# A change to a kernel

A Trainium2 kernel in raw Bass. Each change is traced through the code before it is run; then its result is given, and at the end why.

## The inputs

From the reference program:

~~~python
kernel_name = 'mk_conv_seq_d1_conv_nchw256_175c51'
_drawn_inputs = setup_inputs
def setup_inputs(seed: int = 0):
    np.random.seed(seed)
    _w = jnp.asarray
    def _rec_inputs():
        import jax
        import jax.numpy as jnp
        _gk = jax.random.key(seed)
        x = 7.22e-05 + 1 * jax.random.normal(jax.random.fold_in(_gk, 1), (8, 256, 64, 64), jnp.float32)
        return x
    x = _rec_inputs()
    def _L0_conv_setup():
        import jax, jax.numpy as jnp
        import numpy as np
        from jax import lax
        C = 256
        BN_EPS = 1e-05
        key = jax.random.key(seed)
        ks = jax.random.split(key, 8)
        N, H, W = (8, 64, 64)
        x = jax.random.normal(ks[0], (N, C, H, W), dtype=jnp.float32)
        wh = jax.random.normal(ks[1], (C, C), dtype=jnp.float32) * 0.02
        bh = jnp.zeros((C,), dtype=jnp.float32)
        ww = jax.random.normal(ks[2], (C, C), dtype=jnp.float32) * 0.02
        bw = jnp.zeros((C,), dtype=jnp.float32)
        conv_k = jax.random.normal(ks[3], (C, C, 3, 3), dtype=jnp.float32) * 0.02
        bn_w = jnp.ones((C,), dtype=jnp.float32)
        bn_b = jnp.zeros((C,), dtype=jnp.float32)
        bn_mean = jnp.zeros((C,), dtype=jnp.float32)
        bn_var = jnp.ones((C,), dtype=jnp.float32)
        gamma = jax.random.uniform(ks[4], (1,), dtype=jnp.float32)
        return {'x': x, 'wh': wh, 'bh': bh, 'ww': ww, 'bw': bw, 'conv_k': conv_k, 'bn_w': bn_w, 'bn_b': bn_b, 'bn_mean': bn_mean, 'bn_var': bn_var, 'gamma': gamma}
    _L0_conv_all = _L0_conv_setup()
    _L0_conv_in = {k: v for k, v in _L0_conv_all.items() if k in ('wh', 'bh', 'ww', 'bw', 'conv_k', 'bn_w', 'bn_b', 'bn_mean', 'bn_var', 'gamma', )}
    del _L0_conv_all
    return {
        "x": x,
        "L0_conv_wh": _L0_conv_in["wh"],
        "L0_conv_bh": _L0_conv_in["bh"],
        "L0_conv_ww": _L0_conv_in["ww"],
        "L0_conv_bw": _L0_conv_in["bw"],
        "L0_conv_conv_k": _L0_conv_in["conv_k"],
        "L0_conv_bn_w": _L0_conv_in["bn_w"],
        "L0_conv_bn_b": _L0_conv_in["bn_b"],
        "L0_conv_bn_mean": _L0_conv_in["bn_mean"],
        "L0_conv_bn_var": _L0_conv_in["bn_var"],
        "L0_conv_gamma": _L0_conv_in["gamma"],
    }
def setup_inputs(seed=0):
    import zlib
    import numpy as np
    out = dict(_drawn_inputs(seed))
    spreads = {'L0_conv_bh': (0.0, 0.703),
     'L0_conv_bw': (0.0, 0.629),
     'L0_conv_bn_w': (1.0, 0.2),
     'L0_conv_bn_b': (0.0, 0.1),
     'L0_conv_bn_mean': (0.0, 0.1),
     'L0_conv_bn_var': (1.0, 0.2)}
    factors = {'L0_conv_wh': 8.0, 'L0_conv_ww': 8.0}
    for name, (base, spread) in spreads.items():
        noise = np.random.default_rng([zlib.crc32(name.encode()), seed]).standard_normal(out[name].shape)
        drawn = base * np.exp(spread * noise) if base else spread * noise
        out[name] = jnp.asarray(drawn.astype(out[name].dtype))
    for name, factor in factors.items():
        out[name] = (out[name] * factor).astype(out[name].dtype)
    return out
~~~

## The kernel

This version passes the check below.

~~~python
from contextlib import ExitStack
import concourse.bass as bass
from concourse import mybir
F32 = mybir.dt.float32
F32R = mybir.dt.float32r
ALU = mybir.AluOpType
ACT = mybir.ActivationFunctionType
AX = mybir.AxisListType
P = 128
N, C, H, W = 8, 256, 64, 64
CT = C // P
UPG = 4
ROWS = 2 * UPG
GROUPS = H // ROWS
DIR_UNITS = UPG * GROUPS
IMG_UNITS = 2 * DIR_UNITS
COMPS = 4
KW = 3
PAIRS = ROWS // 2
WP = W + 2
STEPS = 4
IMG_STEPS = STEPS * GROUPS
DMA = 16
CONV_BANKS = 2
FREE = 1
SMALL_LOADS = 6
BN_EPS = 1e-5
STEP_COMPS = ((1, 2), (0, 3))
def build(nc, x, wh_t, bh, ww_t, bw, conv_t, bn_params, gamma, out):
    ctx = ExitStack()
    with ctx:
        def sb(name, shape, dt=F32, stack=ctx):
            return stack.enter_context(nc.sbuf_tensor(name, shape, dt))
        def sem(name):
            return ctx.enter_context(nc.semaphore(name))
        image = sb("image", [P, CT, H + 2, W])
        rows = sb("rows", [P, 2, CT, ROWS, W])
        y_hi = sb("y_hi", [P, 2, N, C], F32R)
        y_lo = sb("y_lo", [P, 2, N, C], F32R)
        w_hi = sb("w_hi", [P, CT, COMPS, KW, C], F32R)
        w_lo = sb("w_lo", [P, CT, COMPS, KW, C], F32R)
        st_hl = sb("st_hl", [P, UPG, 2, CT, 2, H])
        st_x = sb("st_x", [P, UPG, 2, CT, H + 1])
        xt_sb = sb("xt_sb", [P, 2, 2, C], F32R)
        probs = sb("probs", [P, 2, CT, C])
        probs_t = sb("probs_t", [P, 4, CT, C])
        neg_max = sb("neg_max", [P, 4, CT])
        rcp = sb("rcp", [P, 2, 2 * CT])
        attn = sb("attn", [P, 2, 2 * CT, H])
        comp = sb("comp", [P, COMPS, CT, PAIRS, W])
        m1 = sb("m1", [P, PAIRS, W])
        m12_sum = sb("m12_sum", [P, PAIRS, W])
        m12_dif = sb("m12_dif", [P, PAIRS, W])
        y_rows = sb("y_rows", [P, PAIRS, 2, W])
        out_sb = sb("out_sb", [P, CT, ROWS, W])
        zero = sb("zero", [P, 2 * CT])
        ident = sb("ident", [P, P])
        gam = sb("gam", [P, 1])
        bn = sb("bn", [P, 4, CT])
        bn_t = sb("bn_t", [P, 6, CT])
        bn_scale = sb("bn_scale", [P, CT])
        bn_bias = sb("bn_bias", [P, CT])
        with ExitStack() as early:
            conv_raw = sb("conv_raw", [P, CT, 3, KW * C], stack=early)
            proj = sb("proj", [P, 2, CT, C], stack=early)
            proj_b = sb("proj_b", [P, 2, C], stack=early)
            sums = sb("sums", [P, 2, CT, N, H], stack=early)
        v_hi = sb("v_hi", [P, 2, COMPS, CT, PAIRS, WP], F32R)
        v_lo = sb("v_lo", [P, 2, COMPS, CT, PAIRS, WP], F32R)
        def ps(name, shape):
            return ctx.enter_context(nc.psum_tensor(name, shape, F32))
        xt_ps = ps("xt_ps", [P, 2, C])
        scores = ps("scores", [P, 2, CT, C])
        pt_ps = ps("pt_ps", [P, 2, CT, C])
        prod = ps("prod", [P, 512])
        conv_ps = ps("conv_ps", [P, 2, 2, PAIRS, W])
        prod_v = prod[:, 0:2 * CT * (H + 1)].rearrange("p (k h) -> p k h", h=H + 1)
        weights_in, small_in, sums_in0, sums_in1 = (sem(s) for s in ("weights_in", "small_in", "sums_in0", "sums_in1"))
        image_in = sem("image_in")
        rows_in = [sem("rows_in0"), sem("rows_in1")]
        ident_ready, pads_ready, ones_ready = sem("ident_ready"), sem("pads_ready"), sem("ones_ready")
        summed, sums_twice, y_psum, y_ready = sem("summed"), sem("sums_twice"), sem("y_psum"), sem("y_ready")
        w_chain, w_ready = sem("w_chain"), sem("w_ready")
        bn_chain, bn_root, bn_ready = sem("bn_chain"), sem("bn_root"), sem("bn_ready")
        v_pads_ready = sem("v_pads_ready")
        x_staged, hi_staged, staged = sem("x_staged"), sem("hi_staged"), sem("staged")
        xt_done, xt_copied = sem("xt_done"), sem("xt_copied")
        scored, max_done, exp_done = sem("scored"), sem("max_done"), sem("exp_done")
        pt_done = sem("pt_done")
        pt_copied = [sem("pt_copied0"), sem("pt_copied1")]
        prod_done, rcp_done, normed, added = sem("prod_done"), sem("rcp_done"), sem("normed"), sem("added")
        comp_done, v_hi_done, v_lo_done = sem("comp_done"), sem("v_hi_done"), sem("v_lo_done")
        conv_done, m1_done, half_done, conv_taken = sem("conv_done"), sem("m1_done"), sem("half_done"), sem("conv_taken")
        relu_done = sem("relu_done")
        stored = [sem("stored0"), sem("stored1")]
        def by_tile(ap):
            return ap.rearrange("(t p) h w -> p t h w", p=P)
        block = ctx.enter_context(nc.Block())
        @block.sync
        def _(sp):
            for s in (image_in, *stored):
                sp.sem_inc(s, FREE)
            sp.dma_start(conv_raw[:], conv_t.rearrange("(t p) kh m -> p t kh m", p=P)).then_inc(weights_in, DMA)
            for d, w_ap in enumerate((wh_t, ww_t)):
                sp.dma_start(proj[:, d], w_ap.rearrange("(t p) c -> p t c", p=P)).then_inc(small_in, DMA)
            for d, b_ap in enumerate((bh, bw)):
                sp.dma_start(proj_b[:, d], b_ap.partition_broadcast(P)).then_inc(small_in, DMA)
            sp.dma_start(bn[:], bn_params).then_inc(small_in, DMA)
            sp.dma_start(gam[:], gamma.partition_broadcast(P)).then_inc(small_in, DMA)
            for i in range(N):
                for t in range(CT):
                    if i:
                        sp.wait_ge(summed, 2 * (CT * (i - 1) + t) + 2)
                    sp.dma_start(image[:, t, 1:H + 1, :], x[N - 1 - i].rearrange("(t p) h w -> t p h w", p=P)[t]) \
                        .then_inc((sums_in0, sums_in1)[t], DMA)
            def load_rows(n, g):
                sp.dma_start(rows[:, g % 2], by_tile(x[n])[:, :, ROWS * g:ROWS * g + ROWS, :]).then_inc(rows_in[g % 2], DMA)
            def one_image(n, last):
                for g in range(2):
                    if not (isinstance(n, int) and n == 0):
                        sp.wait_ge(x_staged, IMG_UNITS * n)
                    load_rows(n, g)
                for g in range(GROUPS + 2):
                    if g + 2 < GROUPS:
                        sp.wait_ge(x_staged, IMG_UNITS * n + DIR_UNITS + UPG * (g + 1))
                        load_rows(n, g + 2)
                    loads = [g - 2] if 2 <= g < GROUPS else [GROUPS - 2, GROUPS - 1] if g == GROUPS else []
                    if loads and not last:
                        c = min(g - 1, GROUPS - 1)
                        sp.wait_ge(comp_done, COMPS * (GROUPS * n + c + 1))
                        for k in loads:
                            sp.dma_start(image[:, :, 1 + ROWS * k:1 + ROWS * (k + 1), :],
                                         by_tile(x[n + 1])[:, :, ROWS * k:ROWS * (k + 1), :]).then_inc(image_in, DMA)
                    if g >= 2:
                        for m in range(CT):
                            sp.wait_ge(relu_done, FREE + CT * (GROUPS * n + g - 2) + m + 1)
                            sp.dma_start(by_tile(out[n])[:, m, ROWS * (g - 2):ROWS * (g - 1), :], out_sb[:, m]) \
                                .then_inc(stored[m], DMA)
            one_image(0, False)
            with sp.Fori(1, N - 1) as n:
                one_image(n, False)
            one_image(N - 1, True)
            for m in range(CT):
                sp.wait_ge(stored[m], FREE + DMA * N * GROUPS)
        @block.gpsimd
        def _(pool):
            pool.sem_inc(v_lo_done, FREE)
            nc.gpsimd.memset(ident[:], 0.0).then_inc(w_chain, 1)
            pool.wait_ge(w_chain, 1)
            nc.gpsimd.affine_select(out=ident[:], in_=ident[:], compare_op=ALU.not_equal, fill=1.0, base=0,
                                    pattern=[[-1, P]], channel_multiplier=1).then_inc(ident_ready, 1)
            nc.gpsimd.memset(image[:, :, 0, :], 0.0)
            nc.gpsimd.memset(image[:, :, H + 1, :], 0.0).then_inc(pads_ready, 1)
            nc.gpsimd.memset(st_x[:, :, :, :, H:H + 1].rearrange("p u j t o -> p (u j t) o"), 1.0)
            ones = nc.gpsimd.memset(zero[:], 0.0)
            ones.then_inc(ones_ready, 1)
            pool.wait_ge(weights_in, DMA)
            count = [1]
            def link(ins):
                count[0] += 1
                ins.then_inc(w_chain, 1)
                pool.wait_ge(w_chain, count[0])
            def split_weights(t, c, w):
                hi, lo = (a[:, t, c].rearrange("p k c -> p (k c)") for a in (w_hi, w_lo))
                link(nc.gpsimd.tensor_scalar(hi, w, 1.0, 0.0, ALU.mult, ALU.add))
                return nc.gpsimd.tensor_tensor(lo, w, hi.bitcast(F32), ALU.subtract)
            for t in range(CT):
                g0, g1, g2 = (conv_raw[:, t, k] for k in range(3))
                split_weights(t, 0, g0)
                link(split_weights(t, 3, g2))
                link(nc.gpsimd.tensor_tensor(g0, g0, g2, ALU.add))
                link(nc.gpsimd.tensor_scalar(g0, g0, 0.5, 0.0, ALU.mult, ALU.add))
                link(nc.gpsimd.tensor_scalar(g1, g1, 0.5, 0.0, ALU.mult, ALU.add))
                link(nc.gpsimd.tensor_tensor(g2, g0, g1, ALU.subtract))
                split_weights(t, 2, g2)
                link(nc.gpsimd.tensor_tensor(g0, g0, g1, ALU.add))
                last = split_weights(t, 1, g0)
            last.then_inc(w_ready, 1)
            def split(u, p, start=False):
                pool.wait_ge(x_staged, u + 1)
                if not start:
                    pool.wait_ge(xt_done, u - UPG + 1)
                whole = st_x[:, p].rearrange("p j t h -> p (j t) h")[:, :, 0:H]
                parts = st_hl[:, p].rearrange("p j t a h -> p (j t) a h")
                nc.gpsimd.tensor_tensor(parts[:, :, 0].bitcast(F32R), whole, zero[:].unsqueeze(2).broadcast_to([P, 2 * CT, H]),
                                        ALU.add).then_inc(hi_staged, 1)
                pool.wait_ge(hi_staged, u + 1)
                nc.gpsimd.tensor_tensor(parts[:, :, 1], whole, parts[:, :, 0], ALU.subtract).then_inc(staged, 1)
            def add(u, s, dst):
                pool.wait_ge(normed, u + 1)
                a = attn[:, s].rearrange("p (j t) h -> p j t h", j=2)
                for j in range(2):
                    ins = nc.gpsimd.tensor_tensor(dst[:, j], dst[:, j], a[:, j], ALU.add)
                ins.then_inc(added, 1)
            def add_cols(u, s, w0):
                add(u, s, image[:, :, 1:H + 1, bass.ds(w0, 2)].rearrange("p t h j -> p j t h"))
            def add_rows(u, s, r0):
                add(u, s, image[:, :, bass.ds(r0 + 1, 2), :].rearrange("p t j w -> p j t w"))
            def lo_parts(before, s):
                for i in range(COMPS):
                    pool.wait_ge(v_hi_done, before + i + 1)
                    nc.gpsimd.tensor_tensor(v_lo[:, s, i, :, :, 1:W + 1], comp[:, i],
                                            v_hi[:, s, i, :, :, 1:W + 1].bitcast(F32), ALU.subtract).then_inc(v_lo_done, 1)
            pool.wait_ge(w_ready, 1)
            pool.wait_ge(summed, 2 * CT * N)
            pool.wait_ge(y_ready, 2 * N)
            for v in (v_hi, v_lo):
                vb = v[:].bitcast(F32).rearrange("p s i t r w -> p (s i t r) w")
                nc.gpsimd.memset(vb[:, :, 0:1], 0.0)
                pads = nc.gpsimd.memset(vb[:, :, WP - 1:WP], 0.0)
            pads.then_inc(v_pads_ready, 1)
            with pool.Fori(0, N) as n:
                u0 = IMG_UNITS * n
                v0 = u0 + DIR_UNITS
                chunks = GROUPS * n
                for p in range(UPG):
                    split(u0 + p, p, start=True)
                with pool.Fori(0, GROUPS) as g:
                    for p in range(UPG):
                        u = UPG * g + p
                        split(u0 + u + UPG, p)
                        add_cols(u0 + u, p % 2, 2 * u)
                def row_group(g, s, ahead=True, lo=True):
                    for p in range(UPG):
                        u = UPG * g + p
                        if ahead:
                            split(v0 + u + UPG, p)
                        add_rows(v0 + u, p % 2, 2 * u)
                        if p == 1 and lo:
                            lo_parts(COMPS * (chunks + g - 1), 1 - s)
                row_group(0, 0, lo=False)
                with pool.Fori(0, GROUPS // 2 - 1) as h:
                    row_group(2 * h + 1, 1)
                    row_group(2 * h + 2, 0)
                row_group(GROUPS - 1, 1, ahead=False)
                lo_parts(COMPS * (chunks + GROUPS - 1), (GROUPS - 1) % 2)
        @block.scalar
        def _(act):
            act.sem_inc(relu_done, FREE)
            act.wait_ge(bn_chain, 1)
            nc.scalar.activation(bn_t[:, 1], bn_t[:, 0], ACT.Sqrt).then_inc(bn_root, 1)
            act.wait_ge(summed, 2 * CT * N)
            for d in range(2):
                for i in range(N):
                    k = d * N + i
                    if k >= 2:
                        act.wait_ge(y_psum, k - 1)
                    nc.scalar.copy(probs[:, k % 2, :, 0:2 * H].rearrange("p t (a h) -> p t a h", a=2),
                                   sums[:, d, :, i].unsqueeze(2).broadcast_to([P, CT, 2, H])).then_inc(sums_twice, 1)
            def copy_xt(u, s, start=False):
                act.wait_ge(xt_done, u + 1)
                if not start:
                    act.wait_ge(scored, 2 * (u - 2) + 2)
                nc.scalar.copy(xt_sb[:, s], xt_ps[:]).then_inc(xt_copied, 1)
            def exp(b, j, slot, start=False):
                act.wait_ge(max_done, b + 1)
                if not start:
                    act.wait_ge(pt_done, b - 1)
                for t in range(CT):
                    ins = nc.scalar.activation(probs[:, j, t], scores[:, j, t], ACT.Exp, bias=neg_max[:, slot, t:t + 1])
                ins.then_inc(exp_done, 1)
            def stage(u, p, src, start=False):
                if not start:
                    act.wait_ge(prod_done, u - UPG + 1)
                nc.scalar.copy(st_x[:, p, :, :, 0:H], src).then_inc(x_staged, 1)
            def stage_cols(u, p, w0, start=False):
                stage(u, p, image[:, :, 1:H + 1, bass.ds(w0, 2)].rearrange("p t h j -> p j t h"), start)
            def stage_rows(u, p, s, loads):
                if p == 0:
                    act.wait_ge(rows_in[s], DMA * loads)
                stage(u, p, rows[:, s, :, 2 * p:2 * p + 2, :].rearrange("p t j w -> p j t w"))
            def copy_pt(u, p, start=False):
                act.wait_ge(pt_done, 2 * u + 1)
                if not start:
                    act.wait_ge(prod_done, u - 1)
                nc.scalar.copy(probs_t[:, 2 * (p % 2)], pt_ps[:, 0]).then_inc(pt_copied[0], 1)
            def unit(u, p, stage_ahead, first=False, last=False):
                start = first and p == 0
                if p % 2 == 0 and not start:
                    copy_pt(u - 1, p - 1, start=first)
                exp(2 * u, 0, 2 * (p % 2), start)
                if not (last and p == UPG - 1):
                    copy_xt(u + 1, (p + 1) % 2, start)
                stage_ahead(u + 2)
                exp(2 * u + 1, 1, 2 * (p % 2) + 1, start)
            def hi_parts(c, s):
                for i in range(COMPS):
                    act.wait_ge(comp_done, COMPS * c + i + 1)
                    nc.scalar.copy(v_hi[:, s, i, :, :, 1:W + 1], comp[:, i]).then_inc(v_hi_done, 1)
            def conv_step(c, q):
                m = q // 2
                if q % 2 == 0:
                    act.wait_ge(conv_done, STEPS * c + q + 1)
                    nc.scalar.copy(m1[:], conv_ps[:, 0, 0]).then_inc(m1_done, 1)
                else:
                    act.wait_ge(conv_taken, CONV_BANKS + STEPS * c + q + 1)
                    act.wait_ge(stored[m], FREE + DMA * c)
                    nc.scalar.activation(out_sb[:, m].rearrange("p (t r) w -> p t r w", r=2), y_rows[:], ACT.Relu,
                                         bias=bn_bias[:, m:m + 1], scale=bn_scale[:, m:m + 1]).then_inc(relu_done, 1)
            act.wait_ge(bn_ready, 1)
            act.wait_ge(v_pads_ready, 1)
            with act.Fori(0, N) as n:
                u0 = IMG_UNITS * n
                v0 = u0 + DIR_UNITS
                chunks = GROUPS * n
                loads = GROUPS // 2 * n
                act.wait_ge(image_in, FREE + DMA * GROUPS * n)
                for p in range(2):
                    stage_cols(u0 + p, p, 2 * p, start=True)
                copy_xt(u0, 0, start=True)
                def cols_ahead(p, w0, start=False):
                    return lambda u: stage_cols(u, (p + 2) % UPG, w0, start)
                def rows_ahead(p, s, loads):
                    return lambda u: stage_rows(u, (p + 2) % UPG, s, loads)
                for p in range(UPG):
                    unit(u0 + p, p, cols_ahead(p, 2 * (p + 2), start=p < 2), first=True)
                with act.Fori(1, GROUPS - 1) as g:
                    for p in range(UPG):
                        u = UPG * g + p
                        unit(u0 + u, p, cols_ahead(p, 2 * (u + 2)))
                for p in range(UPG):
                    u = DIR_UNITS - UPG + p
                    unit(u0 + u, p, cols_ahead(p, 2 * (u + 2)) if p < 2 else rows_ahead(p, 0, loads + 1))
                def row_group(g, s, next_loads, conv=True, split=True, last=False):
                    for p in range(UPG):
                        ahead = rows_ahead(p, s, None) if p < 2 else (lambda u: None) if last else rows_ahead(p, 1 - s, next_loads)
                        unit(v0 + UPG * g + p, p, ahead, last=last)
                        if conv:
                            conv_step(chunks + g - 2, p)
                    if split:
                        hi_parts(chunks + g - 1, 1 - s)
                row_group(0, 0, loads + 1, conv=False, split=False)
                row_group(1, 1, loads + 2, conv=False)
                with act.Fori(1, GROUPS // 2 - 1) as h:
                    row_group(2 * h, 0, loads + h + 1)
                    row_group(2 * h + 1, 1, loads + h + 2)
                row_group(GROUPS - 2, 0, loads + GROUPS // 2)
                row_group(GROUPS - 1, 1, None, last=True)
                copy_pt(u0 + IMG_UNITS - 1, UPG - 1)
                hi_parts(chunks + GROUPS - 1, (GROUPS - 1) % 2)
                for c in (GROUPS - 2, GROUPS - 1):
                    for q in range(STEPS):
                        conv_step(chunks + c, q)
        @block.vector
        def _(dve):
            dve.wait_ge(small_in, SMALL_LOADS * DMA)
            root, r0, r1, half = (bn_t[:, i] for i in range(1, 5))
            count = [0]
            def link(ins):
                count[0] += 1
                ins.then_inc(bn_chain, 1)
                dve.wait_ge(bn_chain, count[0])
            link(nc.vector.tensor_scalar(bn_t[:, 0], bn[:, 3], BN_EPS, None, ALU.add))
            dve.wait_ge(bn_root, 1)
            link(nc.vector.reciprocal(r0, root))
            link(nc.vector.tensor_tensor(r1, bn_t[:, 0], r0, ALU.mult))
            link(nc.vector.tensor_tensor(half, r1, root, ALU.add))
            link(nc.vector.tensor_scalar(half, half, 0.5, None, ALU.mult))
            link(nc.vector.reciprocal(r0, half))
            link(nc.vector.tensor_tensor(bn_scale[:], bn[:, 0], r0, ALU.mult))
            link(nc.vector.tensor_tensor(r1, bn[:, 2], bn_scale[:], ALU.mult))
            nc.vector.tensor_tensor(bn_bias[:], bn[:, 1], r1, ALU.subtract).then_inc(bn_ready, 1)
            for i in range(N):
                for t in range(CT):
                    dve.wait_ge((sums_in0, sums_in1)[t], DMA * (i + 1))
                    half_image = image[:, t, 1:H + 1, :]
                    nc.vector.tensor_reduce(sums[:, 0, t, N - 1 - i], half_image, AX.X, ALU.add).then_inc(summed, 1)
                    nc.vector.tensor_reduce(sums[:, 1, t, N - 1 - i], half_image.rearrange("p h w -> p w h"),
                                            AX.X, ALU.add).then_inc(summed, 1)
            for d in range(2):
                for i in range(N):
                    k = d * N + i
                    dve.wait_ge(y_psum, k + 1)
                    y = attn[:, k % 2].rearrange("p k h -> p (k h)")
                    link(nc.vector.scalar_tensor_tensor(out=y, in0=scores[:, k % 2, 0], scalar=1.0 / W,
                                                        in1=proj_b[:, d], op0=ALU.mult, op1=ALU.add))
                    link(nc.vector.tensor_copy(y_hi[:, d, i], y))
                    nc.vector.tensor_tensor(y_lo[:, d, i], y, y_hi[:, d, i].bitcast(F32), ALU.subtract).then_inc(y_ready, 1)
            def maximum(b, j, slot):
                dve.wait_ge(scored, b + 1)
                nc.vector.tensor_reduce(neg_max[:, slot], scores[:, j], AX.X, ALU.max, negate=True).then_inc(max_done, 1)
            def copy_unit(u, p, j, start=False):
                dve.wait_ge(pt_done, 2 * u + j + 1)
                if not start:
                    dve.wait_ge(prod_done, u - 1)
                nc.vector.tensor_copy(probs_t[:, 2 * (p % 2) + j], pt_ps[:, j]).then_inc(pt_copied[j], 1)
            def norm(u, s, start=False):
                dve.wait_ge(prod_done, u + 1)
                nc.vector.reciprocal(rcp[:, s], prod_v[:, :, H]).then_inc(rcp_done, 1)
                if not start:
                    dve.wait_ge(added, u - 1)
                dve.wait_ge(rcp_done, u + 1)
                nc.vector.scalar_tensor_tensor(out=attn[:, s], in0=prod_v[:, :, 0:H], scalar=gam[:, 0:1],
                                               in1=rcp[:, s].unsqueeze(2).broadcast_to([P, 2 * CT, H]),
                                               op0=ALU.mult, op1=ALU.mult).then_inc(normed, 1)
            def unit(u, p, first=False):
                maximum(2 * u, 0, 2 * (p % 2))
                if not (first and p == 0) and p % 2:
                    copy_unit(u - 1, p - 1, 0, start=first and p < 3)
                if not (first and p < 2):
                    norm(u - 2, p % 2, start=first)
                maximum(2 * u + 1, 1, 2 * (p % 2) + 1)
                if not (first and p == 0):
                    copy_unit(u - 1, p - 1, 1, start=first and p < 3)
            def transform(c, r, u, base):
                dve.wait_ge(added, u)
                dve.wait_ge(v_lo_done, FREE + base)
                around = image[:, :, bass.ds(r, ROWS + 2), :]
                d = [around[:, :, i:i + ROWS - 1:2, :] for i in range(4)]
                for i, (a, b, op) in enumerate(((0, 2, ALU.subtract), (1, 2, ALU.add), (2, 1, ALU.subtract), (1, 3, ALU.subtract))):
                    nc.vector.tensor_tensor(comp[:, i], d[a], d[b], op).then_inc(comp_done, 1)
            def conv_step(c, q):
                m, k = q // 2, STEPS * c + q
                if q % 2 == 0:
                    dve.wait_ge(m1_done, CT * c + m + 1)
                    nc.vector.tensor_tensor(m12_sum[:], conv_ps[:, 0, 1], m1[:], ALU.add)
                    nc.vector.tensor_tensor(m12_dif[:], m1[:], conv_ps[:, 0, 1], ALU.subtract).then_inc(conv_taken, 1)
                else:
                    dve.wait_ge(conv_done, k + 1)
                    dve.wait_ge(conv_taken, CONV_BANKS + k)
                    dve.wait_ge(relu_done, FREE + CT * c + m)
                    nc.vector.tensor_tensor(y_rows[:, :, 0], conv_ps[:, 1, 0], m12_sum[:], ALU.add)
                    nc.vector.tensor_tensor(y_rows[:, :, 1], m12_dif[:], conv_ps[:, 1, 1], ALU.subtract).then_inc(conv_taken, 1)
            dve.sem_inc(conv_taken, CONV_BANKS)
            dve.wait_ge(pads_ready, 1)
            with dve.Fori(0, N) as n:
                u0 = IMG_UNITS * n
                v0 = u0 + DIR_UNITS
                chunks = GROUPS * n
                def transform_chunk(g):
                    transform(chunks + g, ROWS * g, v0 + UPG * (g + 1) + 1, COMPS * (chunks + g))
                for p in range(UPG):
                    unit(u0 + p, p, first=True)
                with dve.Fori(1, GROUPS + 1) as g:
                    for p in range(UPG):
                        unit(u0 + UPG * g + p, p)
                for p in range(UPG):
                    unit(v0 + UPG + p, p)
                transform_chunk(0)
                with dve.Fori(2, GROUPS) as g:
                    for p in range(UPG):
                        unit(v0 + UPG * g + p, p)
                        if p == UPG - 1:
                            transform_chunk(g - 1)
                        conv_step(chunks + g - 2, p)
                last = u0 + IMG_UNITS - 1
                norm(last - 1, 0)
                copy_unit(last, UPG - 1, 1)
                norm(last, 1)
                transform(chunks + GROUPS - 1, ROWS * (GROUPS - 1), last + 1, COMPS * (chunks + GROUPS - 1))
                for c in (GROUPS - 2, GROUPS - 1):
                    for q in range(STEPS):
                        conv_step(chunks + c, q)
        @block.tensor
        def _(pe):
            pe.wait_ge(small_in, SMALL_LOADS * DMA)
            for d in range(2):
                for i in range(N):
                    k = d * N + i
                    pe.wait_ge(sums_twice, k + 1)
                    if k >= 2:
                        pe.wait_ge(y_ready, k - 1)
                    for t in range(CT):
                        ins = nc.tensor.matmul(scores[:, k % 2, 0], probs[:, k % 2, t, 0:2 * H], proj[:, d, t], start=t == 0, stop=t == CT - 1)
                    ins.then_inc(y_psum, 1)
            pe.wait_ge(ident_ready, 1)
            pe.wait_ge(ones_ready, 1)
            pe.wait_ge(w_ready, 1)
            pe.wait_ge(y_ready, 2 * N)
            def transpose_x(u, p, start=False):
                pe.wait_ge(staged, u + 1)
                if not start:
                    pe.wait_ge(xt_copied, u)
                for j in range(2):
                    for t in range(CT):
                        ins = nc.tensor.transpose(xt_ps[:, j, t * P:(t + 1) * P],
                                                  st_hl[:, p, j, t].rearrange("p a h -> p (a h)"), ident[:])
                ins.then_inc(xt_done, 1)
            def score(u, p, j, d, start=False):
                pe.wait_ge(xt_copied, u + 1)
                if not start:
                    pe.wait_ge(exp_done, 2 * u + j - 1)
                for t in range(CT):
                    for y, flag in ((y_hi, True), (y_lo, False)):
                        ins = nc.tensor.matmul(scores[:, j, t], xt_sb[:, p % 2, j, t * P:(t + 1) * P],
                                               y[:, d, 2 * p + j], start=flag, stop=not flag)
                ins.then_inc(scored, 1)
            def transpose_p(u, j, start=False):
                pe.wait_ge(exp_done, 2 * u + j + 1)
                if not start:
                    pe.wait_ge(pt_copied[j], u)
                for t in range(CT):
                    for k in range(CT):
                        ins = nc.tensor.transpose(pt_ps[:, j, k, t * P:(t + 1) * P],
                                                  probs[:, j, t, k * P:(k + 1) * P], ident[:])
                ins.then_inc(pt_done, 1)
            def product(u, p, start=False):
                for j in range(2):
                    pe.wait_ge(pt_copied[j], u + 1)
                if not start:
                    pe.wait_ge(normed, u)
                for j in range(2):
                    for t in range(CT):
                        for k in range(CT):
                            ins = nc.tensor.matmul(prod_v[:, CT * j + t, :],
                                                   probs_t[:, 2 * (p % 2) + j, k, t * P:(t + 1) * P],
                                                   st_x[:, p, j, k, :], start=k == 0, stop=k == CT - 1)
                ins.then_inc(prod_done, 1)
            def unit(u, p, d, first=False, ahead=True):
                start, before = first and p == 0, not (first and p == 0)
                score(u, p, 0, d, start)
                if before:
                    transpose_p(u - 1, 0, start=first and p == 1)
                if ahead:
                    transpose_x(u + 1, (p + 1) % UPG)
                if not (first and p < 2):
                    product(u - 2, (p - 2) % UPG, start=first and p == 2)
                score(u, p, 1, d, start)
                if before:
                    transpose_p(u - 1, 1, start=first and p == 1)
            def conv_step(c, q, s):
                m, half, k = q // 2, q % 2, STEPS * c + q
                if q == 0:
                    pe.wait_ge(v_lo_done, FREE + COMPS * (c + 1))
                pe.wait_ge(conv_taken, CONV_BANKS + k - 1)
                for b, i in enumerate(STEP_COMPS[half]):
                    parts = [(t, kw, w, v) for t in range(CT) for kw in range(KW)
                             for w, v in ((w_hi, v_hi), (w_hi, v_lo), (w_lo, v_hi))]
                    for a, (t, kw, w, v) in enumerate(parts):
                        ins = nc.tensor.matmul(conv_ps[:, half, b], w[:, t, i, kw, m * P:(m + 1) * P],
                                               v[:, s, i, t, :, kw:kw + W], start=a == 0, stop=a == len(parts) - 1)
                ins.then_inc(conv_done, 1)
            with pe.Fori(0, N) as n:
                u0 = IMG_UNITS * n
                v0 = u0 + DIR_UNITS
                chunks = GROUPS * n
                transpose_x(u0, 0, start=True)
                for p in range(UPG):
                    unit(u0 + p, p, 0, first=True)
                with pe.Fori(1, GROUPS) as g:
                    for p in range(UPG):
                        unit(u0 + UPG * g + p, p, 0)
                with pe.Fori(0, 2) as g:
                    for p in range(UPG):
                        unit(v0 + UPG * g + p, p, 1)
                def row_group(g, s, last=False):
                    for p in range(UPG):
                        unit(v0 + UPG * g + p, p, 1, ahead=not (last and p == UPG - 1))
                        conv_step(chunks + g - 2, p, s)
                with pe.Fori(1, GROUPS // 2 - 1) as h:
                    row_group(2 * h, 0)
                    row_group(2 * h + 1, 1)
                row_group(GROUPS - 2, 0)
                row_group(GROUPS - 1, 1, last=True)
                last = u0 + IMG_UNITS - 1
                product(last - 1, UPG - 2)
                transpose_p(last, 0)
                transpose_p(last, 1)
                product(last, UPG - 1)
                for c in (GROUPS - 2, GROUPS - 1):
                    for q in range(STEPS):
                        conv_step(chunks + c, q, c % 2)
def kernel(x, L0_conv_wh, L0_conv_bh, L0_conv_ww, L0_conv_bw, L0_conv_conv_k, L0_conv_bn_w, L0_conv_bn_b,
           L0_conv_bn_mean, L0_conv_bn_var, L0_conv_gamma):
    import concourse.bacc as bacc
    import numpy as np
    from concourse.bass_utils import run_bass_kernel_spmd
    arrays = {
        "x": np.ascontiguousarray(x),
        "wh_t": np.ascontiguousarray(np.asarray(L0_conv_wh).T),
        "bh": np.ascontiguousarray(L0_conv_bh),
        "ww_t": np.ascontiguousarray(np.asarray(L0_conv_ww).T),
        "bw": np.ascontiguousarray(L0_conv_bw),
        "conv_t": np.ascontiguousarray(np.asarray(L0_conv_conv_k).transpose(1, 2, 3, 0)).reshape(C, 3, KW * C),
        "bn_params": np.ascontiguousarray(np.stack([L0_conv_bn_w, L0_conv_bn_b, L0_conv_bn_mean, L0_conv_bn_var])
                                          .reshape(4, CT, P).transpose(2, 0, 1)),
        "gamma": np.ascontiguousarray(L0_conv_gamma),
    }
    nc = bacc.Bacc("TRN2", target_bir_lowering=False, num_devices=1)
    aps = {name: nc.dram_tensor(name, a.shape, mybir.dt.from_np(a.dtype), kind="ExternalInput").ap()
           for name, a in arrays.items()}
    out = nc.dram_tensor("out", (N, C, H, W), F32, kind="ExternalOutput").ap()
    build(nc, **aps, out=out)
    result = run_bass_kernel_spmd(nc, [arrays], core_ids=[0])
    return result.results[0]["out"]
~~~

## The check

Each version is built for the chip and then run in the instruction-level simulator with its race detector on. The run must end, and the outputs must be finite and agree with the reference within bounds. A version can fail by a data race, a semaphore race, a deadlock, NaN or inf, wrong values, a read of memory that it has not written, or a refusal by the build. The simulator fills memory that was never written with NaN and refuses most reads of bytes that still belong to an earlier tile.

## Change 1, to the kernel above

~~~diff
--- before.py
+++ after.py
@@ -53,7 +53,6 @@
         m12_dif = sb("m12_dif", [P, PAIRS, W])
         y_rows = sb("y_rows", [P, PAIRS, 2, W])
         out_sb = sb("out_sb", [P, CT, ROWS, W])
-        zero = sb("zero", [P, 2 * CT])
         ident = sb("ident", [P, P])
         gam = sb("gam", [P, 1])
         bn = sb("bn", [P, 4, CT])
@@ -118,10 +117,12 @@
             def one_image(n, last):
                 for g in range(2):
                     if not (isinstance(n, int) and n == 0):
+                        sp.wait_ge(staged, IMG_UNITS * n)
                         sp.wait_ge(x_staged, IMG_UNITS * n)
                     load_rows(n, g)
                 for g in range(GROUPS + 2):
                     if g + 2 < GROUPS:
+                        sp.wait_ge(staged, IMG_UNITS * n + DIR_UNITS + UPG * (g + 1))
                         sp.wait_ge(x_staged, IMG_UNITS * n + DIR_UNITS + UPG * (g + 1))
                         load_rows(n, g + 2)
                     loads = [g - 2] if 2 <= g < GROUPS else [GROUPS - 2, GROUPS - 1] if g == GROUPS else []
@@ -151,8 +152,7 @@
                                     pattern=[[-1, P]], channel_multiplier=1).then_inc(ident_ready, 1)
             nc.gpsimd.memset(image[:, :, 0, :], 0.0)
             nc.gpsimd.memset(image[:, :, H + 1, :], 0.0).then_inc(pads_ready, 1)
-            nc.gpsimd.memset(st_x[:, :, :, :, H:H + 1].rearrange("p u j t o -> p (u j t) o"), 1.0)
-            ones = nc.gpsimd.memset(zero[:], 0.0)
+            ones = nc.gpsimd.memset(st_x[:, :, :, :, H:H + 1].rearrange("p u j t o -> p (u j t) o"), 1.0)
             ones.then_inc(ones_ready, 1)
             pool.wait_ge(weights_in, DMA)
             count = [1]
@@ -176,16 +176,14 @@
                 link(nc.gpsimd.tensor_tensor(g0, g0, g1, ALU.add))
                 last = split_weights(t, 1, g0)
             last.then_inc(w_ready, 1)
-            def split(u, p, start=False):
-                pool.wait_ge(x_staged, u + 1)
-                if not start:
-                    pool.wait_ge(xt_done, u - UPG + 1)
-                whole = st_x[:, p].rearrange("p j t h -> p (j t) h")[:, :, 0:H]
-                parts = st_hl[:, p].rearrange("p j t a h -> p (j t) a h")
-                nc.gpsimd.tensor_tensor(parts[:, :, 0].bitcast(F32R), whole, zero[:].unsqueeze(2).broadcast_to([P, 2 * CT, H]),
-                                        ALU.add).then_inc(hi_staged, 1)
+            def split(u, p, src):
                 pool.wait_ge(hi_staged, u + 1)
-                nc.gpsimd.tensor_tensor(parts[:, :, 1], whole, parts[:, :, 0], ALU.subtract).then_inc(staged, 1)
+                nc.gpsimd.tensor_tensor(st_hl[:, p, :, :, 1, :], src, st_hl[:, p, :, :, 0, :],
+                                        ALU.subtract).then_inc(staged, 1)
+            def split_cols(u, p, w0):
+                split(u, p, image[:, :, 1:H + 1, bass.ds(w0, 2)].rearrange("p t h j -> p j t h"))
+            def split_rows(u, p, s):
+                split(u, p, rows[:, s, :, 2 * p:2 * p + 2, :].rearrange("p t j w -> p j t w"))
             def add(u, s, dst):
                 pool.wait_ge(normed, u + 1)
                 a = attn[:, s].rearrange("p (j t) h -> p j t h", j=2)
@@ -214,19 +212,23 @@
                 v0 = u0 + DIR_UNITS
                 chunks = GROUPS * n
                 for p in range(UPG):
-                    split(u0 + p, p, start=True)
-                with pool.Fori(0, GROUPS) as g:
+                    split_cols(u0 + p, p, 2 * p)
+                with pool.Fori(0, GROUPS - 1) as g:
                     for p in range(UPG):
                         u = UPG * g + p
-                        split(u0 + u + UPG, p)
+                        split_cols(u0 + u + UPG, p, 2 * (u + UPG))
                         add_cols(u0 + u, p % 2, 2 * u)
+                for p in range(UPG):
+                    u = DIR_UNITS - UPG + p
+                    split_rows(v0 + p, p, 0)
+                    add_cols(u0 + u, p % 2, 2 * u)
                 def row_group(g, s, ahead=True, lo=True):
                     for p in range(UPG):
                         u = UPG * g + p
                         if ahead:
-                            split(v0 + u + UPG, p)
+                            split_rows(v0 + u + UPG, p, 1 - s)
                         add_rows(v0 + u, p % 2, 2 * u)
-                        if p == 1 and lo:
+                        if p == 0 and lo:
                             lo_parts(COMPS * (chunks + g - 1), 1 - s)
                 row_group(0, 0, lo=False)
                 with pool.Fori(0, GROUPS // 2 - 1) as h:
@@ -260,6 +262,9 @@
                     ins = nc.scalar.activation(probs[:, j, t], scores[:, j, t], ACT.Exp, bias=neg_max[:, slot, t:t + 1])
                 ins.then_inc(exp_done, 1)
             def stage(u, p, src, start=False):
+                if not start:
+                    act.wait_ge(xt_done, u - UPG + 1)
+                nc.scalar.copy(st_hl[:, p, :, :, 0, :].bitcast(F32R), src).then_inc(hi_staged, 1)
                 if not start:
                     act.wait_ge(prod_done, u - UPG + 1)
                 nc.scalar.copy(st_x[:, p, :, :, 0:H], src).then_inc(x_staged, 1)
@@ -325,10 +330,10 @@
                     for p in range(UPG):
                         ahead = rows_ahead(p, s, None) if p < 2 else (lambda u: None) if last else rows_ahead(p, 1 - s, next_loads)
                         unit(v0 + UPG * g + p, p, ahead, last=last)
+                        if p == 2 and split:
+                            hi_parts(chunks + g - 1, 1 - s)
                         if conv:
                             conv_step(chunks + g - 2, p)
-                    if split:
-                        hi_parts(chunks + g - 1, 1 - s)
                 row_group(0, 0, loads + 1, conv=False, split=False)
                 row_group(1, 1, loads + 2, conv=False)
                 with act.Fori(1, GROUPS // 2 - 1) as h:
@@ -436,11 +441,12 @@
                         unit(u0 + UPG * g + p, p)
                 for p in range(UPG):
                     unit(v0 + UPG + p, p)
-                transform_chunk(0)
+                    if p == 2:
+                        transform_chunk(0)
                 with dve.Fori(2, GROUPS) as g:
                     for p in range(UPG):
                         unit(v0 + UPG * g + p, p)
-                        if p == UPG - 1:
+                        if p == 2:
                             transform_chunk(g - 1)
                         conv_step(chunks + g - 2, p)
                 last = u0 + IMG_UNITS - 1
@@ -495,11 +501,11 @@
                                                   probs[:, j, t, k * P:(k + 1) * P], ident[:])
                 ins.then_inc(pt_done, 1)
             def product(u, p, start=False):
+                pe.wait_ge(x_staged, u + 1)
+                if not start:
+                    pe.wait_ge(normed, u)
                 for j in range(2):
                     pe.wait_ge(pt_copied[j], u + 1)
-                if not start:
-                    pe.wait_ge(normed, u)
-                for j in range(2):
                     for t in range(CT):
                         for k in range(CT):
                             ins = nc.tensor.matmul(prod_v[:, CT * j + t, :],
~~~

### Trace

1. Hunks in order.
 - `zero` is dropped.
 - SP adds `wait_ge(staged, ...)` beside both `x_staged` waits.
 - Pool drops the `zero` memset, so `ones_ready` rides on the `st_x` ones memset.
 - Pool `split` loses the hi half, waits on `hi_staged` only, and subtracts from `image` or `rows` instead of `st_x`.
 - The last column trip on Pool is peeled to call `split_rows`.
 - `lo_parts` moves from p=1 to p=0.
 - ACT `stage` writes the hi half of `st_hl`, then `st_x`.
 - ACT `hi_parts` moves from after the group to p=2, before `conv_step`.
 - DVE `transform_chunk` moves to p=2.
 - PE `product` waits for `x_staged`, takes `normed` first, and interleaves the `pt_copied[j]` waits.

2. Does anything still use `zero`, or miss its memset? Its only reader was the old `split`. The ones column `st_x[..., H:H+1]` is now the instruction carrying `ones_ready`, and PE waits for that before any product. ACT writes `0:H` only, so its bytes are disjoint. Nothing is left dangling.

3. Are the new operands legal? The ACT copy writes `st_hl[:, p, :, :, 0, :].bitcast(F32R)`, SBUF to SBUF, as `hi_parts` does for `v_hi`. The Pool subtract has three free dims [2, 2, 64]; the column source has steps 1, 66*64 and 64. `lo_parts` already runs a Pool `tensor_tensor` written with three free dims, though its merge to fewer. No PSUM operand is involved. Column indices reach 2*(UPG*6+3+4)=62 with width 2, within W=64. Space shrinks.

4. `st_hl` hi writes. Unit u overwrites slot p last used by u-4. ACT waits `xt_done >= u-3`, so unit u-4 is transposed. For the first four units of an image, `start=True` skips this. In image 1, slots 0..3 were read by units 60..63, and ACT had run `copy_xt` for all of them, each waiting `xt_done`. Pool writes the lo half after `hi_staged >= u+1`, so it inherits that order although its own `xt_done` wait is gone. PE transposes after `staged >= u+1`, which covers both halves.

5. `st_x` used to be proved ready through `staged`, since `split` read it. That proof is gone. `product(u)` now has `pe.wait_ge(x_staged, u + 1)`, which replaces it. ACT rewrites a slot after `prod_done >= u-3`. For the first four units of the next image, ACT waits for the full `image_in` count, whose last two loads SP issues only after chunk 7's `comp_done`; that transform waits `added` for the last unit, hence its product. Closed.

6. Are `rows` slots reloaded under Pool's new reads? `load_rows(n, g+2)` goes into slot g%2 after `staged >= 64n+32+4(g+1)` and the same `x_staged`. With n=0, g=0 that is 36, all four units of row group 0, read by both engines. For a new image both reach 64n. Pool's slot index: in group g it splits group g+1 from slot `1 - s`, matching (g+1)%2; the peeled trip takes units 32..35 from slot 0. Data arrival is carried by ACT's `rows_in` wait at p=0 ahead of `hi_staged`.

7. Does `split_cols` see altered columns? Pool reads columns of unit u+4 before adding unit u. `add_cols(u)` writes only columns 2u and 2u+1 after `normed`, which follows `prod_done`, `x_staged` and, through scoring, `staged`. So both ACT copies and Pool's own read precede the write by semaphores, and the Trainium skill's warning that consecutive Pool instructions are no barrier is met. Image reload comes after row-phase transforms, long after these reads.

8. `transform_chunk(g-1)` at p=2 reads padded rows 8g-8..8g+1. Row 8g+1 belongs to unit 4g of the row phase, and the wait is `added >= v0+4g+1`. Later adds in group g start at padded row 8g+3. No overlap. The `comp` overwrite waits `v_lo_done` for chunk g-2, which itself follows `v_hi_done`.

9. Can the move form a cycle? Take group g.
 - DVE in unit 4g+2 runs both maxima, `norm(4g)` and `copy_unit(4g+1, 1)`, then transform waits for Pool's add of 4g.
 - Pool at p=0 first waits `hi_staged` for 4g+4. ACT issues that in `stage_ahead` of unit 4g+2, before `hi_parts`; it needs `copy_xt(4g+3)` and `xt_done` for 4g.
 - PE transposes 4g+3 after its split, made in Pool group g-1 at p=3.
 - Pool then adds 4g (normed already reachable) and waits `v_hi_done`.
 - ACT's second exp needs DVE's second maximum, which precedes transform, and PE's `transpose_p(4g+1, 1)`, which needs earlier work only.
 - ACT `hi_parts` takes comp 0..3; Pool follows; all resume.
 Pool's next split, 4g+5, is needed by PE only in unit 4g+4. The chain runs one way.

10. Ends of that loop. Group 1: DVE runs `transform_chunk(0)` in its separate block at p=2, ACT `row_group(1,1)` splits chunk 0, and Pool `row_group(1,1)` takes lo chunk 0. Group 7: Pool has `ahead=False`, so it adds 28 then takes lo chunk 6; ACT at p=2 does chunk 6. Chunk 7 stays in the tails. All counts agree, 4 per chunk.

11. `hi_parts` now precedes `conv_step(g-2, 2)`. It writes chunk g-1 in slot (g-1)%2, whereas PE is still reading chunk g-2 from the other slot. The prior tenant, chunk g-3, finished when ACT passed `conv_step(g-3, 3)` in group g-1, whose `conv_taken` wait follows `conv_done`. The `v_lo` writes inherit this through `v_hi_done`. Would the conv steps lock? DVE and ACT both place transform or hi before step 2, and steps 0 and 1 are already taken.

12. `product` interleaving: `normed >= u` guards the `prod` bank before the j=0 matmuls, and j=1 waits for DVE's copy issued in the preceding unit. `prod_done` is on the final matmul. The DVE copy does not wait on this product, only on `prod_done >= u-1`, so there is no loop. SP's row load for group g+1 needs splits through group g-1, already past.

13. Semaphores: `hi_staged` now has ACT as its only incrementer and `staged` has Pool, so no wait can be met by mixed sources. Values are unchanged numerically, hi being the F32R rounding and lo its residue.

14. Weighing: no fault remains. The riskiest access is Pool's direct read of `rows` against SP's reload, closed by the added `sp.wait_ge(staged, ...)`; next is the early `v_hi` write, closed by ACT's `conv_taken` wait. The forecast is a pass.

Verdict before the run: it passes the check (chance of passing: 88 in 100).

### Result

The version failed with a data race.

~~~text
RaceCondition: Single-core race (core 0)
READ(image) without proper synchronization with prior op WRITE(image) which is Pool instruction #139, but this READ is only synchronized with Pool instructions through #138.
Prior Instruction I-764 :  PL TensorTensor wait:S[normed]>=R[Pool_tmp_761] out=[dt.float32@image_set+126:[[8448, 128], [4224, 2], [64, 64]]] in=[dt.float32@image_set+126:[[8448, 128], [4224, 2], [64, 64]], dt.float32@attn_set+256:[[512, 128], [1, 128]]] op=AluOpType.add 
Current Instruction I-771 :  PL TensorTensor wait:S[normed]>=R[Pool_tmp_730] out=[dt.float32@image_set+64:[[8448, 128], [4224, 2], [1, 64]]] in=[dt.float32@image_set+64:[[8448, 128], [4224, 2], [1, 64]], dt.float32@attn_set:[[512, 128], [1, 128]]] op=AluOpType.add 
~~~

## Trying a fix

The message sets Pool #139, the write of `image_set+126`, against I-771, the read at `image_set+64`. Offset 126 is padded row 1, column 62, so #139 is the j=0 half of `add_cols` for unit 31. I-771 is the first `add_rows` of unit 32 and crosses that column. Its `normed` wait proves only `added >= 31` through DVE's `norm`, plus the split of unit 35, which precedes the add of unit 31. Before the change, the old `split` for unit 36, called between the two adds, incremented `hi_staged` on Pool and waited for it. Moving that half to ACT, the replacement of the `split` body, removed this self-wait. A repair must prove all column adds complete before any row add. Column units are mutually disjoint, as are row units, so one `added >= v0` wait at the phase boundary suffices.

~~~diff
--- before.py
+++ after.py
@@ -231,4 +231,5 @@
                         if p == 0 and lo:
                             lo_parts(COMPS * (chunks + g - 1), 1 - s)
+                pool.wait_ge(added, v0)
                 row_group(0, 0, lo=False)
                 with pool.Fori(0, GROUPS // 2 - 1) as h:
~~~

Unit 31's j=1 add carries the increment that makes `added` equal `v0`, in every image since each contributes 64. Waiting for it covers both halves and all earlier column adds before any row add. Those adds are already issued and need nothing later on Pool, so no cycle arises, and no space is added. The remaining risk is a later fault hidden by this stop, chiefly in the moved `hi_parts` or at image boundaries; recounting those waits shows none. Chance of passing: 88 in 100.

The patched version passed the check.

The run confirms that the added wait removes the race and exposes no second fault or deadlock; the patched version was not run on a chip. It cures the fault and keeps the whole change. It gives up some overlap: the wait stands before all of `row_group(0, 0, lo=False)`, so neither Pool's split of unit 36 nor the first row add can start while the last column add is unfinished. Row unit 33 already had at least 32 adds proved through `norm`, so no second place needs mending.

## Why change 1 failed

The message itself gives the deciding rule: Pool's program order alone does not count as ordering a read after an earlier Pool write. A wait or an explicit drain has to prove that write complete. Before the change, `pool.wait_ge(hi_staged, u + 1)` did so as a by-product. Harm on a chip is unclear: both operands cover 128 partitions from 0, so the same Q7 core serves each partition in both instructions.

The trace in hindsight. Step 14, "no fault remains", fails because no step visited column adds against row adds on `image`. Step 7 covered `split_cols` and the ACT copies against `add_cols`, not `add_rows` against `add_cols`. Step 13 noted that `hi_staged` "now has ACT as its only incrementer" and checked only for mixed sources, so it assumed that moving the increment cost no ordering. Step 4 saw a lost wait but followed it only for `st_hl`.

Printed code would have shown the gap: `add_cols` of unit 31 touches columns 62 and 63 of padded rows 1 to 64, `add_rows` of unit 32 touches rows 1 and 2, and `dve.wait_ge(added, u - 1)` gives only 31 adds for unit 32.

To carry over. When a semaphore's increment moves from one engine to another, check what the old engine's wait on its own increment ordered among its other instructions. Here, check it where the access pattern turns from columns to rows of one buffer.
